# A change to a kernel

A Trainium2 kernel in raw Bass. Each change is traced through the code before it is run; then its result is given, and at the end why.

## The inputs

The reference program's inputs, by name, type and shape:

~~~text
x: float32 [16, 100, 1024]
ctx_4096: float32 [16, 361, 1024]
L0_xattn_Wq: float32 [1024, 4096]
L0_xattn_Wk: float32 [1024, 512]
L0_xattn_Wv: float32 [1024, 512]
L0_xattn_Wo: float32 [4096, 1024]
L0_ffn_c1_w: float32 [16, 1024]
L0_ffn_c2_w: float32 [3584, 16]
L0_ffn_w1: float32 [3584, 1024]
L0_ffn_w2t: float32 [3584, 1024]
~~~

## The kernel

This version passes the check below. Parts that the changes do not touch are left out, as marked.

~~~python
from contextlib import ExitStack
import concourse.bass as bass
from concourse import mybir
ALU = mybir.AluOpType
ACT = mybir.ActivationFunctionType
AX = mybir.AxisListType
F32 = mybir.dt.float32
F32R = mybir.dt.float32r
BF16 = mybir.dt.bfloat16
P = 128
EPS = 1e-5
PAIRS = ((0, 0), (0, 1), (1, 0))
# ... lines 13 to 33 left out
def keyvals(nc, sem, x, ctx, wk, wv, wq, ident, stage, xf, pair_raw, q_landed, k_dram, v_dram):
# ... lines 35 to 46 left out
    assert odd in (32, 64, 96) and rest and full % 2 == 0 and (NX // P) % 2 == 0
# ... lines 48 to 67 left out
    def sent(tile, G):
        return 16 * sum(len(rows_of(2 * g + tile // 2)) for g in range(G))
# ... lines 70 to 79 left out
    def pieces(G):
        return sum(len(xf_pieces(t)) for t in range(2 * G))
# ... lines 82 to 95 left out
    with ExitStack() as mem:
        def sb(n, shape, dt=F32):
            return mem.enter_context(nc.sbuf_tensor("kv_" + n, shape, dt))
# ... lines 99 to 287 left out
        def _(dve):
# ... lines 289 to 324 left out
            def add(to, b, part):
                dve.tensor_tensor(to, bank[:, b, :], part, ALU.add).then_inc(by_dve, 1)
# ... lines 327 to 341 left out
            def sum_b(n):
# ... lines 343 to 346 left out
                elif n == 1:
# ... lines 348 to 350 left out
                elif n == 2:
# ... lines 352 to 404 left out
def queries(nc, sem, x, wq, ident, stage, xf, pair_raw, base, first_landed, q_dram, k_dram, k_landed, scale):
    batches, rows, hidden = x.shape
    _, d, heads, _ = q_dram.shape
# ... lines 408 to 412 left out
    NS = batches // (2 * per)
# ... lines 414 to 416 left out
    ends = [s * apart + apart - 1 for s in range(NS)]
    tiles = [(s, j, i * rows, rows, x[2 * per * s + per * j + i])
             for s in range(1, NS) for j in range(2) for i in range(per)]
# ... lines 420 to 435 left out
    with ExitStack() as mem:
        def sb(n, shape, dt=F32):
            return mem.enter_context(nc.sbuf_tensor("pr_" + n, shape, dt))
# ... lines 439 to 561 left out
        def _(act):
# ... lines 563 to 570 left out
            def high_x(s, i):
                if i in (1, 3, 4, 5):
                    wait_t(act, s, {1: 1, 3: 0, 4: 2, 5: 3}[i])
                elif s:
                    act.wait_ge(xf_full, of_set[s][len(of_set[s]) // 2 - 1 if i == 0 else -1] + 1)
                if s:
                    act.wait_ge(prod, 7 * ends[s - 1] + i + 1)
# ... lines 578 to 597 left out
            for G in range(NG):
                s = work[G][0]
                for i in range(7):
# ... lines 601 to 618 left out
                    if G == ends[s] and s + 1 < NS:
# ... lines 620 to 623 left out
        def _(dve):
# ... lines 625 to 661 left out
            def add(to, b, part):
                dve.scalar_tensor_tensor(out=to[:, :], in0=bank[:, b, :width], scalar=scale, in1=part[:, :],
                                         op0=ALU.mult, op1=ALU.add).then_inc(by_dve, 1)
            def sum_w(G, n):
# ... lines 666 to 669 left out
                elif n == 1:
                    dve.wait_ge(s_made, 4 * G + 1)
                    last = dve.tensor_tensor(sf[:, 1], sf[:, 0], r[:, 0, :half, :], ALU.subtract)
                elif n == 2:
# ... lines 674 to 678 left out
            def sum_x(s, n):
# ... lines 680 to 683 left out
                elif n == 1:
                    wait_t(dve, s, 0)
                    dve.tensor_tensor(tf[:, 1], xf[:, half:, 1, :], tf[:, 0], ALU.subtract).then_inc(t_made, 1)
                elif n == 2:
# ... lines 688 to 706 left out
            for G in range(NG):
                s = work[G][0]
                for i in range(7):
# ... lines 710 to 737 left out
                    if s + 1 < NS:
                        if G == ends[s] - 1 and i in (2, 3, 5):
                            sum_x(s + 1, (2, 3, 5).index(i))
                        if G == ends[s]:
# ... lines 742 to 749 left out
def attend(nc, sem, q_dram, k_dram, v_dram, o_dram, ident, k_raw, k_landed, o_free, ahead):
# ... lines 751 to 766 left out
    spans = ((0, split), (split, cols))
    assert left * groups == P and NC * P <= 512
# ... lines 769 to 796 left out
    with ExitStack() as mem:
        def sb(n, shape, dt=F32):
            return mem.enter_context(nc.sbuf_tensor(n, shape, dt))
# ... lines 800 to 823 left out
        def tail_blocks(b, part):
            return tail[b % 2][:, part, :].rearrange("p (g c) -> p g c", g=groups)[:, :, :left]
        def pt_of(I, part):
            _, G, t = place(I)
            if t is None:
                return pt_tail[:, part, :, :]
            if t < TG // 2:
                return pt_first[:, part, :, t * P:(t + 1) * P]
            return pt_second[G % 2][:, part, :, (t - TG // 2) * P:(t - TG // 2 + 1) * P]
        @block.sync
        def _(sp):
# ... lines 835 to 861 left out
            for b in range(batches):
                more = b + 1 < batches
                if more:
# ... lines 865 to 877 left out
        def _(pool):
# ... lines 879 to 882 left out
            pool.sem_inc(o_free[0], 16)
            pool.sem_inc(o_free[1], 16)
            def split_q(G, part, h):
                at = slice(h * split, (h + 1) * split)
                if part == 0 and h == 0:
# ... lines 888 to 890 left out
                if part == 0:
# ... lines 892 to 920 left out
            for part in range(2):
                for h in range(2):
                    split_q(0, part, h)
            for k in range(NC):
                low_v(0, k)
            for I in range(N + LAG + 1):
                if I < N:
# ... lines 928 to 931 left out
                    if t is not None and t < 3 and G + 1 < NGR:
                        for part, h in (((0, 0), (0, 1)), ((1, 0),), ((1, 1),))[t]:
                            split_q(G + 1, part, h)
# ... lines 935 to 942 left out
        def _(pe):
            def turn_k(b, g):
# ... lines 945 to 949 left out
                elif g == 3:
# ... lines 951 to 979 left out
            def weigh(G, h, s):
                b, g = divmod(G, groups)
                lo, hi = spans[h]
# ... lines 983 to 1100 left out
def second_norm_and_gates(nc, sem, source, stats, keep, x1s, x1t, ident, rank, inter, c1_raw, c2_raw, landed, c1t, c2s,
# ... lines 1102 to 1104 left out
    tiles = [(a, min(P, tokens - a)) for a in range(0, tokens, P)]
# ... lines 1106 to 1113 left out
    S = len(keep)
# ... lines 1115 to 1121 left out
    with ExitStack() as mem:
        def sb(n, shape, dt=F32):
            return mem.enter_context(nc.sbuf_tensor("mid_" + n, shape, dt))
# ... lines 1125 to 1133 left out
        def columns(g):
            return tiles[zg[g][0]][0], sum(tiles[zg[g][1] - 1])
        @block.sync
        def _(sp):
            for t, (a, n) in enumerate(tiles):
                if t < len(keep):
                    continue
# ... lines 1141 to 1157 left out
        def _(dve):
            def low_part(t):
                a, n = tiles[t]
                dve.wait_ge(high, t + 1)
                dve.tensor_tensor(x1_at(1, a, a + n), turned_ps[t % B][:, :, :n],
                                  x1_at(0, a, a + n).bitcast(F32), ALU.subtract).then_inc(low, 1)
            def low_gate(r):
# ... lines 1165 to 1169 left out
                elif r < rounds:
# ... lines 1171 to 1202 left out
            for t in range(NT):
                low_part(t)
# ... lines 1205 to 1209 left out
        def _(act):
            def high_gate(r):
# ... lines 1212 to 1215 left out
                elif r < rounds:
# ... lines 1217 to 1226 left out
            def high_part(t):
                a, n = tiles[t]
                act.wait_ge(turned, t + 1)
                act.activation(x1_at(0, a, a + n), turned_ps[t % B][:, :, :n], ACT.Copy).then_inc(high, 1)
# ... lines 1231 to 1243 left out
            for t in range(NT):
                high_part(t)
# ... lines 1246 to 1252 left out
        def _(pe):
# ... lines 1254 to 1256 left out
            def turn(t):
                a, n = tiles[t]
                if t % 2 == 0:
                    pe.wait_ge(ready_act, t // 2 + 1)
                else:
                    pe.wait_ge(ready_pool, t // 2 + 1)
                if t >= B:
                    pe.wait_ge(low, t - B + 1)
                elif t == 0:
                    pe.wait_ge(g_done, rounds - 1)
                for c in range(chunks):
                    last = pe.transpose(turned_ps[t % B][:, c, :n], raw[t][:n, c * P:(c + 1) * P], ident[:n, :n])
                last.then_inc(turned, 1)
            def factors(g):
                lo, hi = columns(g)
                gate_bank(rounds + g)
                pe.wait_ge(low, zg[g][1])
                for c in range(chunks):
                    for b in range(2):
                        last = pe.matmul(banks[:, bank_of[rounds + g], :hi - lo], c1t[:, c, :], x1_at(b, lo, hi)[:, c, :],
                                         start=(c == 0 and b == 0), stop=(c == chunks - 1 and b == 1))
                last.then_inc(g_full, 1)
            pe.wait_ge(landed, 32 * len(starts))
            for r in range(rounds):
                gate_bank(r)
                for k in range(per):
                    at = banks[:, bank_of[r], k * P:(k + 1) * P]
                    if r < 2:
                        last = pe.transpose(at, c1_raw[:, (4 * r + k) * P:(4 * r + k + 1) * P], ident[:, :])
                    else:
                        last = pe.transpose(at, c2_raw[:, per * (r - 2) + k, :], ident[:, :])
                last.then_inc(g_full, 1)
            for t in range(NT):
                turn(t)
                for g in range(NZ):
                    if t == min(zg[g][1] + 1, NT - 1) and g < NZ - 1:
                        factors(g)
            factors(NZ - 1)
class SparseTiles:
    R_HIDDEN, R_DOWN, SUMS = 5, 5, 1
    def __init__(self, sem, S, groups, per, idx, keep, value, totals, w1, w2t):
        self.S, self.groups, self.tokens = S, groups, S * P
        self.idx, self.keep, self.value, self.totals, self.w1, self.w2t = idx, keep, value, totals, w1, w2t
        self.gathered = [sem(f"row_gathered{i}") for i in range(max(self.R_HIDDEN, self.R_DOWN))]
        self.done, self.clipped = sem("row_done"), sem("value_clipped")
        dots = [("in", n % S, n // S) for n in range(S * groups)]
        sums = [("out", n % S, n // S) for n in range(S * groups)]
        bodies = groups // per - 1
        self.hidden, self.body = [], [range(0)]
        for b in range(bodies):
            first = len(self.hidden)
            mine = dots[len(dots) * b // bodies:len(dots) * (b + 1) // bodies]
            assert mine[-1][2] // per <= b + 1
            self.hidden += mine
            if b:
                self.hidden += sums[self.SUMS * (b - 1):self.SUMS * b]
            self.body.append(range(first, len(self.hidden)))
        self.down = sums[self.SUMS * (bodies - 1):]
    def earlier(self, steps, k):
        return max([j for j in range(k) if steps[j][:2] == steps[k][:2]], default=None)
    def gather(self, pool, kind, s, g, row):
        return pool.indirect_dma_start(row[:, :], None, (self.w1 if kind == "in" else self.w2t)[:, :],
                                       bass.IndirectOffsetOnAxis(self.idx[:, s, g:g + 1], 0))
    def column(self, s, g):
        return self.value[:, g * self.S + s:g * self.S + s + 1]
    def dot(self, dve, s, g, row):
        return dve.tensor_tensor_reduce(row[:, :], row[:, :], self.keep[s][:, :], 1.0, 0.0, ALU.mult, ALU.add,
                                        self.column(s, g))
    def clip(self, dve, steps):
        at = self.value[:, steps[0][2] * self.S + steps[0][1]:steps[-1][2] * self.S + steps[-1][1] + 1]
        return dve.tensor_scalar(at, at, 0.0, None, ALU.max)
    def axpy(self, dve, s, g, row, total):
        return dve.scalar_tensor_tensor(out=total[:, :], in0=row[:, :], scalar=self.column(s, g), in1=total[:, :],
                                        op0=ALU.mult, op1=ALU.add)
def hidden_layer(nc, sem, w1, x1t, c2s, zs, h_dram, ident, closed, sparsity, stored, sparse, residual, raw, landed, spare,
                 ahead):
    inter, hidden = w1.shape
    chunks, blocks = hidden // P, inter // P
    pairs = blocks // 2
    skip = sparse.tokens
    tokens = x1t.shape[3]
    tiles = 4
    width = tokens // tiles
# ... lines 1340 to 1350 stand in the diff
        at, n = k * P - skip, P if k < tt - 1 else tail
        for t in range(tiles):
            lo, hi = max(at, t * width), min(at + n, (t + 1) * width)
            if lo < hi:
                parts[t].append((k, n, lo - at, hi - at, lo - t * width, hi - t * width))
    turned = sem("w1_turned")
    high, low = sem("w1_high"), sem("w1_low")
    gated, topped, compared = sem("gated"), sem("topped"), sem("compared")
    masked, step = sem("masked"), sem("mask_step")
    summed, h_out, made = sem("h_summed"), sem("h_out"), sem("keys_made")
    waited = sem("gate_waited")
    slots = sparse.R_HIDDEN
    gathered = sparse.gathered
    base_made, idx_made, dotted, clipped = sem("base_made"), sem("idx_made"), sparse.done, sparse.clipped
    totals_in = sem("totals_in")
    with ExitStack() as mem:
        def sb(n, shape, dt=F32):
            return mem.enter_context(nc.sbuf_tensor("hid_" + n, shape, dt))
        w = [sb(f"w{i}", [P, 2, chunks, P], F32R) for i in range(2)]
        top = sb("top", [P, tt * per])
        lead = [sb(f"lead{x}", [P, pair, g], BF16) for x, g in enumerate(spans)]
        keys = sb("keys", [P, sparsity])
        key_bf = sb("key_bf", [P, sparsity, most], BF16)
        equal = [sb(f"equal{x}", [P, pair, sparsity, g], BF16) for x, g in enumerate(spans)]
        mask = [[sb(f"mask{i}_{x}", [P, pair, sparsity, g], BF16) for x, g in enumerate(spans)] for i in range(2)]
        half = sb("half", [P, pair, sparsity // 2, most], BF16)
        quarter = sb("quarter", [P, pair, sparsity // 4, most], BF16)
        h = [spare[1][:, i * tokens:(i + 1) * tokens] for i in range(2)]
        base = keys[:, :sparse.groups]
        ring = [spare[2][1], spare[0], spare[1][:, 2 * tokens:2 * tokens + hidden], sb("ring3", [P, hidden]), spare[2][0]]
        lent = [max(k for k in range(len(sparse.hidden)) if k % slots == i) for i in (0, 4)]
        gate = mem.enter_context(nc.psum_tensor("gate", [P, 2, 512], F32))
        turn = mem.enter_context(nc.psum_tensor("turn", [P, 2, 512], F32))
        acc = mem.enter_context(nc.psum_tensor("hid_acc", [P, tiles, 512], F32))
        block = mem.enter_context(nc.Block())
        w1_v = w1.rearrange("(j p) n -> j p n", p=P)
        def over_pairs(eng, body):
            body(0, 0, True, True)
            with eng.Fori(0, pairs // 2 - 1) as k:
                body(2 * k + 1, 1, True, False)
                body(2 * k + 2, 0, True, False)
            body(pairs - 1, 1, False, False)
        @block.sync
        def _(sp):
            def load(j, p):
                sp.dma_start(raw[p][:, :], w1_v[bass.ds(j, 1)].rearrange("a p n -> (a p) n")).then_inc(landed[p], 16)
            def store(j, p):
                sp.wait_ge(h_out, tiles * (j + 2))
                sp.dma_start(h_dram[bass.ds(j, 1)].rearrange("a p n -> (a p) n"), h[p][:, :]).then_inc(stored[p], 16)
            for s in range(sparse.S):
                sp.dma_start(sparse.totals[s][:, :], residual[s * P:(s + 1) * P, :]).then_inc(totals_in, 16)
            with sp.Fori(0, pairs - 1) as i:
                for p in range(2):
                    sp.wait_ge(turned, 2 * (2 * i + p + 1))
                    load(2 * i + p + 2, p)
                    store(2 * i + p, p)
            sp.wait_ge(turned, 2 * (blocks - 1))
            ahead.load_weights(sp, 0)
            sp.wait_ge(turned, 2 * blocks)
            ahead.load_weights(sp, 1)
            store(blocks - 2, 0)
            sp.wait_ge(dotted, max(lent) + 1)
            for p in range(2):
                sp.wait_ge(stored[p], 16 * (blocks // 4))
            ahead.load_left(sp, 0)
            ahead.load_left(sp, 1)
            store(blocks - 1, 1)
        @block.gpsimd
        def _(pool):
            pool.iota(keys[:, :], [[-1, sparsity]], base=sparsity, channel_multiplier=0,
                      allow_small_or_imprecise_dtypes=True).then_inc(made, 1)
            pool.wait_ge(made, 1)
            pool.tensor_scalar(key_bf[:, :, :], keys[:, :].rearrange("q (c a) -> q c a", a=1).to_broadcast(
                [P, sparsity, most]), 1.0 / P, None, ALU.mult).then_inc(made, 1)
            pool.wait_ge(made, 2)
            pool.iota(base, [[sparsity, sparse.groups]], base=sparsity, channel_multiplier=0,
                      allow_small_or_imprecise_dtypes=True).then_inc(base_made, 1)
            pool.sem_inc(stored[0], 16)
            pool.sem_inc(stored[1], 16)
            pool.sem_inc(h_out, tiles)
            pool.sem_inc(summed, tiles)
            pool.sem_inc(compared, 1)
            for k, (kind, s, g) in enumerate(sparse.hidden):
                if kind == "in":
                    pool.wait_ge(idx_made, g // per + 1)
                if k >= slots:
                    pool.wait_ge(dotted, k - slots + 1)
                sparse.gather(pool, kind, s, g, ring[k % slots]).then_inc(gathered[k % slots], 16)
        @block.tensor
        def _(pe):
            def turn_w(i, p, s):
                if s == 0:
                    pe.wait_ge(landed[p], 16 * (i + 1))
                for c in range(4):
# ... lines 1445 to 1456 stand in the diff
            def close(m, p, t):
                for x, (k, n, a, b, lo, hi) in enumerate(parts[t]):
                    x_half, at = divmod(2 * k + p, spans[0])
                    last = pe.matmul(acc[:, t, lo:hi], mask[m][x_half][:n, :, :, at].rearrange("q a b -> q (a b)"),
                                     closed[:n, a:b], start=False, stop=(x == len(parts[t]) - 1))
                last.then_inc(summed, 1)
            def sums(j, p, t):
                pe.wait_ge(h_out, tiles * j + t + 1)
                for c in range(chunks):
                    for a, b in PAIRS:
                        pe.matmul(acc[:, t, :width], w[p][:, a, c, :],
                                  x1t[:, b, c, t * width:(t + 1) * width],
                                  start=(c == 0 and (a, b) == PAIRS[0]), stop=False)
            def body(i, m, more, first):
                for p in range(2):
                    j = 2 * i + p
                    another = more or p == 0
                    early = first and p == 0
# ... lines 1475 to 1512 stand in the diff
        @block.scalar
        def _(act):
            def high_part(j, p, s):
                act.wait_ge(turned, 2 * j + s + 1)
                act.activation(w[p][:, 0, 4 * s:4 * s + 4, :], turn[:, s, :].rearrange("q (c n) -> q c n", c=4),
                               ACT.Copy).then_inc(high, 1)
            def evacuate(i, p, t):
                j = 2 * i + p
                act.wait_ge(summed, tiles * (j + 1) + t + 1)
# ... lines 1522 to 1534 stand in the diff
                last.then_inc(compared, 1)
            def body(i, m, more, first):
                for p in range(2):
                    j = 2 * i + p
                    another = more or p == 0
# ... lines 1540 to 1572 stand in the diff
        @block.vector
        def _(dve):
            def low_part(j, p, s):
# ... lines 1576 to 1589 stand in the diff
                n, g = sparsity // 2, spans[x]
                dve.wait_ge(step, 4 * (2 * i + x) + 1)
                dve.tensor_tensor(half[:, :, :, :g], equal[x][:, :, :n, :], equal[x][:, :, n:, :], ALU.max).then_inc(step, 1)
            def quartered(i, x):
                n, g = sparsity // 4, spans[x]
                dve.wait_ge(step, 4 * (2 * i + x) + 2)
                dve.tensor_tensor(quarter[:, :, :, :g], half[:, :, :n, :g], half[:, :, n:, :g], ALU.max).then_inc(step, 1)
            def leading(i, x):
                dve.wait_ge(step, 4 * (2 * i + x) + 3)
                dve.tensor_reduce(lead[x][:, :, :], quarter[:, :, :, :spans[x]].rearrange("q b c a -> q b a c"), AX.X,
                                  ALU.max).then_inc(step, 1)
            def mark(i, m, x):
                dve.wait_ge(step, 4 * (2 * i + x) + 4)
                dve.tensor_tensor(mask[m][x][:, :, :, :], equal[x][:, :, :, :],
                                  lead[x][:, :, :].rearrange("q b (c a) -> q b c a", c=1).to_broadcast(
                                      [P, pair, sparsity, spans[x]]),
                                  ALU.not_equal).then_inc(masked, 1)
            def indices(i):
                at = slice(i * per, (i + 1) * per)
                for s in range(sparse.S):
                    last = dve.scalar_tensor_tensor(
                        out=sparse.idx[:, s, at].rearrange("q (b a) -> q b a", b=2),
                        in0=lead[0][:, :, 2 * s:2 * s + 2].rearrange("q a b -> q b a"), scalar=-1.0 * P,
                        in1=base[:, at].rearrange("q (b a) -> q b a", b=2), op0=ALU.mult, op1=ALU.add)
                last.then_inc(idx_made, 1)
            def sparse_step(k):
                kind, s, g = sparse.hidden[k]
                dve.wait_ge(gathered[k % slots], 16 * (k // slots + 1))
                if kind == "in":
                    sparse.dot(dve, s, g, ring[k % slots]).then_inc(dotted, 1)
                else:
                    before = sparse.earlier(sparse.hidden, k)
                    if before is None:
                        dve.wait_ge(totals_in, 16 * sparse.S)
                    else:
                        dve.wait_ge(dotted, before + 1)
                    sparse.axpy(dve, s, g, ring[k % slots], sparse.totals[s]).then_inc(dotted, 1)
            def clip(i):
                mine = [k for k in sparse.body[i] if sparse.hidden[k][0] == "in"]
                dve.wait_ge(dotted, mine[-1] + 1)
                sparse.clip(dve, [sparse.hidden[k] for k in mine]).then_inc(clipped, 1)
            def steps(some):
                for k in some:
                    sparse_step(k)
            def tree(i, m, x, between):
                keyed(i, x)
                steps(between[:1])
                halved(i, x)
                quartered(i, x)
                steps(between[1:2])
                leading(i, x)
                steps(between[2:3])
                mark(i, m, x)
# ... lines 1643 to 1688 stand in the diff
            low_part(0, 0, 0)
            low_part(0, 0, 1)
            first_pair()
            for i in range(1, pairs):
                body(i, i % 2, i + 1 < pairs)
def project_out(nc, sem, name, left, first_stored, left_stored, weights, residual, out, w_raw, l_raw, w_landed,
                l_landed, stored, beside, stats, ahead):
    chunks, _, tokens = left.shape
    cols = 512
    halves = weights.shape[1] // cols
    per = 4
    quads = chunks // per
    whole = tokens // P
    tail = tokens - whole * P
    tiles = whole + 1
    r_landed = [sem(f"{name}_r_landed{i}") for i in range(2)]
    w_high, w_low = sem(name + "_w_high"), sem(name + "_w_low")
    l_high, l_low = sem(name + "_l_high"), sem(name + "_l_low")
    used, added = sem(name + "_used"), sem(name + "_added")
    waited, waited_pool = sem(name + "_waited"), sem(name + "_waited_pool")
    waited_dve = sem(name + "_waited_dve")
    assert whole % 2 == 0 and halves * tiles % 2 == 0
    with ExitStack() as mem:
        def sb(n, shape, dt=F32):
            return mem.enter_context(nc.sbuf_tensor(f"{name}_{n}", shape, dt))
        y = [sb(f"y{i}", [P, cols]) for i in range(2)]
        w = sb("w", [P, 2, chunks, cols], F32R)
        l = [sb(f"l{i}", [P, 2, per, P], F32R) for i in range(2)]
        res = [sb(f"res{i}", [P, cols]) for i in range(2)]
        acc = [mem.enter_context(nc.psum_tensor(f"{name}_acc{i}", [P, cols], F32)) for i in range(2)]
        block = mem.enter_context(nc.Block())
        left_v = left.rearrange("(q k) d t -> q d k t", k=per)
        w_v = weights.rearrange("(q k p) n -> q p k n", k=per, p=P)
        def over_half(eng, h, pair, body):
            base = h * tiles
            pair(base)
            with eng.Fori(0, (whole - 2) // 2) as i:
                for s in (2, 3):
                    body(2 * i + s, i + (base + s) // 2, (base + s) % 2, P)
            body(whole, (base + whole) // 2, (base + whole) % 2, tail)
        def at_tile(tt, h, rows):
            return bass.ds(tt * P, rows), slice(h * cols, (h + 1) * cols)
        @block.sync
        def _(sp):
            def load_left(tt, n, u, m, rows):
                j = n[1] * quads + u
                sp.wait_ge(l_low, 2 * quads * n[0] + j + 1)
                sp.sem_inc(waited, 1)
                sp.dma_start(l_raw[j % 2][:, :, :rows],
                             left_v[m][:, :, bass.ds(tt * P, rows)]).then_inc(l_landed[j % 2], 16)
            def load_residual(tt, h, i, p, rows):
                sp.wait_ge(added, 2 * i + p + 1)
                sp.sem_inc(waited, 1)
                sp.dma_start(res[p][:rows, :], residual[at_tile(tt, h, rows)]).then_inc(r_landed[p], 16)
            for h in range(halves):
                def pair(base):
                    for m in range(quads):
                        g = h * quads + m
                        if g == 0:
                            for before, count in first_stored:
                                sp.wait_ge(before, count)
                        if g >= 2:
                            sp.wait_ge(w_low, g + 1)
                            sp.dma_start(w_raw[g % 2][:, :, :],
                                         w_v[m, :, :, h * cols:(h + 1) * cols]).then_inc(w_landed[g % 2], 16)
                        if g >= 1:
                            load_left(0, divmod(base, 2), 2 * m, m, P)
                            load_left(1, divmod(base, 2), 2 * m + 1, m, P)
                        if m == quads // 2:
                            for t in range(2):
                                load_residual(t, h, (base + t) // 2, (base + t) % 2, P)
                    if h == 0:
                        for before, count in left_stored:
                            sp.wait_ge(before, count)
                def body(tt, i, p, rows):
                    for m in range(quads):
                        load_left(tt, (i, p), m, m, rows)
                        if m == quads // 2:
                            load_residual(tt, h, i, p, rows)
                over_half(sp, h, pair, body)
            ahead(sp)
        @block.gpsimd
        def _(pool):
            pool.sem_inc(w_low, 2)
            pool.sem_inc(l_low, 2)
            pool.sem_inc(used, 2)
            pool.sem_inc(added, 2)
            for h in range(halves):
                def body(tt, i, p, rows):
                    pool.wait_ge(added, 2 * i + p + 1 + 2)
                    pool.sem_inc(waited_pool, 1)
                    pool.dma_start(out[at_tile(tt, h, rows)], y[p][:rows, :]).then_inc(stored[p], 16)
# ... lines 1781 to 1787 left out
        def _(act):
# ... lines 1789 to 1793 left out
            for h in range(halves):
# ... lines 1795 to 1805 left out
                def body(tt, i, p, rows):
# ... lines 1807 to 1810 left out
        def _(dve):
# ... lines 1812 to 1816 left out
            def add(tt, h, i, p, rows, units):
                dve.wait_ge(used, 2 + units)
                dve.wait_ge(r_landed[p], 16 * (i + 1))
                if not isinstance(i, int) or i > 0:
                    dve.wait_ge(stored[p], 16 * i)
                dve.tensor_tensor(y[p][:rows, :], acc[p][:rows, :], res[p][:rows, :], ALU.add).then_inc(added, 1)
                if stats is not None:
                    dve.wait_ge(added, 2 * i + p + 1 + 2)
                    dve.sem_inc(waited_dve, 1)
                    dve.bn_stats(stats[:rows, tt, h, :] if isinstance(tt, int)
                                 else stats[:rows, bass.ds(tt, 1), h, :].rearrange("p a n -> p (a n)"),
                                 y[p][:rows, :])
            for h in range(halves):
# ... lines 1830 to 1842 left out
                def body(tt, i, p, rows):
                    for m in range(quads):
                        low_left((i, p), m, rows)
                        if m == 1:
                            add(tt - 1, h, i + p - 1, 1 - p, P, (2 * i + p) * quads)
# ... lines 1848 to 1851 left out
        def _(pe):
# ... lines 1853 to 1861 left out
            for h in range(halves):
# ... lines 1863 to 1869 left out
                def body(tt, i, p, rows):
# ... lines 1871 to 1885 left out
def project_down(nc, sem, left, left_stored, weights, residual, out, sparse, ahead):
    chunks, _, tokens = left.shape
# ... lines 1888 to 1892 left out
    tiles = whole + 1
# ... lines 1894 to 1897 left out
    assert sum(sizes) == chunks and max(sizes) == slots_w
# ... lines 1899 to 1904 left out
    NU = len(units)
# ... lines 1906 to 1910 left out
    assert most == ahead.most
# ... lines 1912 to 1916 left out
    steps = sparse.down
# ... lines 1918 to 1924 left out
    ends = [len(steps) * sum(room[:u + 1]) // sum(room) for u in range(NU)]
    take = [(ends[u - 1] if u else 0, ends[u]) for u in range(NU)]
    with ExitStack() as mem:
        def sb(n, shape, dt=F32):
            return mem.enter_context(nc.sbuf_tensor("w2_" + n, shape, dt))
# ... lines 1930 to 1939 left out
        def _(sp):
# ... lines 1941 to 1963 left out
            for u, (q, t, g) in enumerate(units):
# ... lines 1965 to 1977 left out
                if q == 0:
                    if u in (3, 4, 5, 6):
                        load_residual(u - 3)
                    elif g == 1 and t >= 4:
# ... lines 1982 to 1990 left out
            for s in range(sparse.S):
                sp.wait_ge(consumed, past + len(steps))
# ... lines 1993 to 1996 left out
        def _(pool):
# ... lines 1998 to 2000 left out
            for k, (kind, s, g) in enumerate(steps):
# ... lines 2002 to 2031 left out
        def _(dve):
# ... lines 2033 to 2051 left out
            def sparse_step(k):
                kind, s, g = steps[k]
                row = ring[k % slots]
                dve.wait_ge(gathered[k % slots], 16 * (rows_in[k % slots] + k // slots + 1))
                before = sparse.earlier(steps, k)
# ... lines 2057 to 2081 left out
        def _(pe):
# ... lines 2083 to 2098 left out
            for u, (q, t, g) in enumerate(units):
# ... lines 2100 to 2109 left out
                elif u % PER >= 4:
# ... lines 2111 to 2114 left out
def cross_attention_and_sparse_ffn(nc, x, ctx, wq, wk, wv, wo, c1, c2, w1, w2t, out):
# ... lines 2116 to 2123 left out
    sparsity = 64
# ... lines 2125 to 2127 left out
    with ExitStack() as ctx_all:
        def sem(name):
            return ctx_all.enter_context(nc.semaphore(name))
        def sb(mem, name, shape, dt=F32, side="left"):
            return mem.enter_context(nc.sbuf_tensor(name, shape, dt, side=side))
# ... lines 2133 to 2138 left out
        S = 3
# ... lines 2140 to 2144 left out
        early_sems, early = ctx_all.enter_context(ExitStack()), []
        mem_wo = ctx_all.enter_context(ExitStack())
        with ExitStack() as mem_k:
            def early_sem(name):
                early.append(early_sems.enter_context(nc.semaphore(name)))
                return early[-1]
# ... lines 2151 to 2175 left out
        idx = sb(ctx_all, "idx", [P, S, inter // sparsity], mybir.dt.uint32)
        value = sb(ctx_all, "value", [P, S * inter // sparsity])
        keep = [sb(ctx_all, f"keep{i}", [P, hidden]) for i in range(S)]
        with ExitStack() as mem:
            gate_cleared, gate_landed = sem("gate_cleared"), sem("gate_landed")
            x1_stats = sb(mem, "x1_stats", [P, padded // P, 2, 6])
            def beside(pool):
                load_gate_weights(pool, c1, c2, c1_raw, c2_raw, gate_cleared, gate_landed)
                for used in early:
# ... lines 2185 to 2198 left out
            mem_wo.close()
            early_sems.close()
            totals = [sb(ctx_all, f"total{i}", [P, hidden], side="right") for i in range(S)]
            sparse = SparseTiles(sem, S, inter // sparsity, 2 * P // sparsity, idx, keep, value, totals, w1, w2t)
# ... lines 2203 to 2216 left out
            hidden_layer(nc, sem, w1, x1t, c2s, zs, h_dram, ident, closed, sparsity, h_stored, sparse, x1_flat,
# ... lines 2218 to 2223 left out
def kernel(**inputs):
# ... lines 2225 to 2230 left out
    for name in _INS:
        a = _np.ascontiguousarray(inputs[name])
        arrays[f"in_{name}_dram"] = a
        args.append(nc.dram_tensor(f"in_{name}_dram", a.shape, _mybir.dt.from_np(a.dtype), kind="ExternalInput").ap())
    shape = inputs['x'].shape
    args.append(nc.dram_tensor("out_0_dram", shape, _mybir.dt.from_np(_np.dtype('float32')), kind="ExternalOutput").ap())
# ... lines 2237 to 2239 left out
~~~

## The check

Each version is built for the chip and then run in the instruction-level simulator with its race detector on. The run must end, and the outputs must be finite and agree with the reference within bounds. A version can fail by a data race, a semaphore race, a deadlock, NaN or inf, wrong values, a read of memory that it has not written, or a refusal by the build. The simulator fills memory that was never written with NaN and refuses most reads of bytes that still belong to an earlier tile. The race detector takes semaphore waits and drains, with what follows from them, as order. Queue order serves between TensorE's matmuls and transposes, except in the row-tile case below; on another engine it does not order a compute instruction's write after an earlier compute instruction's read, whatever the distance. It also counts as data races, when nothing orders them, two engines on one PSUM bank and 32-partition quadrant, reads included; two matmuls from different row tiles of one tiling mode into one bank and quadrant; and two Pool instructions in which different Q7 cores both read or both write the same 16 partitions, the cores being counted from each operand's start partition. A wait on an engine's compute instruction covers its earlier compute instructions. Most reads of SBUF or PSUM bytes last written under another tensor's name are refused, padding included.

## Change 1, to the kernel above

~~~diff
--- before.py
+++ after.py
@@ -1340,11 +1340,13 @@
     tt = zs.shape[1] // P
     tail = tokens + skip - (tt - 1) * P
     per = 2 * P // sparsity
-    picks = [(a, min(4, tt - a)) for a in range(0, tt, 4)]
+    picks = [(a, min(2, tt - a)) for a in range(0, tt, 2)]
     NP = len(picks)
-    assert NP == 4
+    assert NP == 7
+    in_half = (4, 3)
+    after = ((0, 1), (2,), (3,), (4,), (5,), (6,), (), ())
     pair = per // 2
-    spans = [sum(n for _, n in picks[2 * x:2 * x + 2]) * 2 for x in range(2)]
+    spans = [sum(n for _, n in some) * 2 for some in (picks[:in_half[0]], picks[in_half[0]:])]
     most = max(spans)
     parts = [[] for _ in range(tiles)]
     for k in range(sparse.S, tt):
@@ -1445,12 +1447,13 @@
                     last = pe.transpose(turn[:, s, c * P:(c + 1) * P], raw[p][:, (4 * s + c) * P:(4 * s + c + 1) * P],
                                         ident[:, :])
                 last.then_inc(turned, 1)
-            def gates(i, k):
+            def gates(i, m, k):
                 a, n = picks[k]
-                pe.wait_ge(compared, NP * i + k + 1)
-                pe.sem_inc(waited, 1)
+                if not isinstance(i, int) or i > 0 or k > 1:
+                    pe.wait_ge(compared, NP * i + k)
+                    pe.sem_inc(waited, 1)
                 for x in range(n):
-                    last = pe.matmul(gate[:, x // 2, (x % 2) * 2 * P:(x % 2 + 1) * 2 * P],
+                    last = pe.matmul(gate[:, (m + k) % 2, x * 2 * P:(x + 1) * 2 * P],
                                      zs[:, (a + x) * P:(a + x + 1) * P], c2s[:, bass.ds(i * 2 * P, 2 * P)],
                                      start=True, stop=True)
                 last.then_inc(gated, 1)
@@ -1475,38 +1478,34 @@
                     late = first and p == 1
                     pe.wait_ge(low, 2 * j + 2)
                     if early:
+                        gates(0, 0, 0)
+                        gates(0, 0, 1)
                         for t in range(tiles):
-                            gates(0, t)
                             sums(j, p, t)
-                        turn_w(0, 1, 0)
-                        turn_w(0, 1, 1)
+                            gates(0, 0, t + 2)
+                            if t == 1:
+                                turn_w(0, 1, 0)
+                                turn_w(0, 1, 1)
+                        gates(0, 0, 6)
                         pe.wait_ge(masked, 2)
                         for t in range(tiles):
                             close(m, p, t)
-                        gates(1, 0)
+                        gates(1, 1, 0)
+                        gates(1, 1, 1)
                         continue
-                    sums(j, p, 0)
-                    if p == 0:
-                        pe.wait_ge(masked, 2 * (i + 1))
-                    close(m, p, 0)
-                    if late:
-                        gates(1, 1)
-                    if another:
-                        turn_w(i + p, 1 - p, 0)
-                    if more and not first:
-                        gates(i + 1, 2 * p)
-                    sums(j, p, 1)
-                    close(m, p, 1)
-                    if late:
-                        gates(1, 2)
-                    if another:
-                        turn_w(i + p, 1 - p, 1)
-                    sums(j, p, 2)
-                    close(m, p, 2)
-                    if more:
-                        gates(i + 1, 2 * p + 1)
-                    sums(j, p, 3)
-                    close(m, p, 3)
+                    for t in range(tiles):
+                        sums(j, p, t)
+                        if (p, t) == (0, 0):
+                            pe.wait_ge(masked, 2 * (i + 1))
+                        close(m, p, t)
+                        if another and t < 2:
+                            turn_w(i + p, 1 - p, t)
+                        if late:
+                            for k in ((2, 3), (4,), (5, 6), ())[t]:
+                                gates(1, 1, k)
+                        elif more:
+                            for k in after[4 * p + t]:
+                                gates(i + 1, 1 - m, k)
             turn_w(0, 0, 0)
             turn_w(0, 0, 1)
             over_pairs(pe, body)
@@ -1522,13 +1521,13 @@
                 if t == 0:
                     act.wait_ge(stored[p], 16 * (i + 1))
                 act.activation(h[p][:, t * width:(t + 1) * width], acc[:, t, :width], ACT.Relu).then_inc(h_out, 1)
-            def signs(i, k):
+            def signs(i, m, k):
                 a, n = picks[k]
                 x_half, at = divmod(2 * a, spans[0])
                 act.wait_ge(topped, NP * i + k + 1)
                 if not isinstance(i, int) or i > 0:
-                    act.wait_ge(masked, 2 * (i - 1) + k // 2 + 1)
-                values = gate[:, :, :].rearrange("q a (b c) -> q (a b) c", c=sparsity)
+                    act.wait_ge(masked, 2 * (i - 1) + k // in_half[0] + 1)
+                values = gate[:, (m + k) % 2, :].rearrange("q (b c) -> q b c", c=sparsity)
                 for x in range(n * per):
                     last = act.activation(equal[x_half][:, x % pair, :, at + x // pair], values[:, x, :], ACT.Sign,
                                           bias=top[:, a * per + x:a * per + x + 1])
@@ -1540,33 +1539,29 @@
                     early = first and p == 0
                     late = first and p == 1
                     if early:
-                        for k in range(NP):
-                            signs(0, k)
+                        for k in range(4):
+                            signs(0, 0, k)
+                        high_part(1, 1, 0)
+                        high_part(1, 1, 1)
+                        for k in range(4, NP):
+                            signs(0, 0, k)
+                        for t in range(tiles):
+                            evacuate(i, p, t)
+                        signs(1, 1, 0)
+                        signs(1, 1, 1)
+                        continue
                     if another:
                         act.wait_ge(summed, tiles * (j + 1))
-                    if early:
-                        high_part(j + 1, 1 - p, 0)
-                        high_part(j + 1, 1 - p, 1)
-                        for t in range(tiles):
-                            evacuate(i, p, t)
-                        signs(1, 0)
-                        continue
-                    evacuate(i, p, 0)
-                    if late:
-                        signs(1, 1)
-                    if another:
-                        high_part(j + 1, 1 - p, 0)
-                    if more and not late:
-                        signs(i + 1, 2 * p)
-                    evacuate(i, p, 1)
-                    if late:
-                        signs(1, 2)
-                    if another:
-                        high_part(j + 1, 1 - p, 1)
-                    evacuate(i, p, 2)
-                    if more:
-                        signs(i + 1, 2 * p + 1)
-                    evacuate(i, p, 3)
+                    for t in range(tiles):
+                        evacuate(i, p, t)
+                        if another and t < 2:
+                            high_part(j + 1, 1 - p, t)
+                        if late:
+                            for k in ((2, 3), (4,), (5, 6), ())[t]:
+                                signs(1, 1, k)
+                        elif more:
+                            for k in after[4 * p + t]:
+                                signs(i + 1, 1 - m, k)
             high_part(0, 0, 0)
             high_part(0, 0, 1)
             over_pairs(act, body)
@@ -1576,14 +1571,14 @@
                 dve.wait_ge(high, 2 * j + s + 1)
                 dve.tensor_tensor(w[p][:, 1, 4 * s:4 * s + 4, :], turn[:, s, :].rearrange("q (c n) -> q c n", c=4),
                                   w[p][:, 0, 4 * s:4 * s + 4, :].bitcast(F32), ALU.subtract).then_inc(low, 1)
-            def largest(i, k):
+            def largest(i, m, k):
                 a, n = picks[k]
                 g = n * per
-                values = gate[:, :, :].rearrange("q a (b c) -> q (a b) c", c=sparsity)[:, :g, :]
+                values = gate[:, (m + k) % 2, :].rearrange("q (b c) -> q b c", c=sparsity)[:, :g, :]
                 dve.wait_ge(gated, NP * i + k + 1)
                 dve.tensor_reduce(top[:, a * per:a * per + g], values, AX.X, ALU.max, negate=True).then_inc(topped, 1)
             def keyed(i, x):
-                dve.wait_ge(compared, NP * i + 2 * x + 3)
+                dve.wait_ge(compared, NP * i + sum(in_half[:x + 1]) + 1)
                 dve.tensor_tensor(equal[x][:, :, :, :], equal[x][:, :, :, :], key_bf[:, :, :spans[x]].rearrange(
                     "q (b c) a -> q b c a", b=1).to_broadcast([P, pair, sparsity, spans[x]]), ALU.add).then_inc(step, 1)
             def halved(i, x):
@@ -1643,46 +1638,45 @@
                 if x == 0:
                     indices(i)
             def first_pair():
-                for x in range(2):
-                    largest(0, 2 * x)
-                    largest(0, 2 * x + 1)
-                    tree(0, 0, x, ())
+                for k in range(4):
+                    largest(0, 0, k)
                 low_part(1, 1, 0)
                 low_part(1, 1, 1)
-                largest(1, 0)
-                largest(1, 1)
+                largest(0, 0, 4)
+                largest(0, 0, 5)
+                tree(0, 0, 0, ())
+                largest(0, 0, 6)
+                tree(0, 0, 1, ())
+                largest(1, 1, 0)
+                largest(1, 1, 1)
                 low_part(2, 0, 0)
-                largest(1, 2)
+                largest(1, 1, 2)
+                largest(1, 1, 3)
                 low_part(2, 0, 1)
+                largest(1, 1, 4)
                 tree(1, 1, 0, ())
-                largest(1, 3)
+                largest(1, 1, 5)
+                largest(1, 1, 6)
                 tree(1, 1, 1, ())
             def body(i, m, more):
                 mine = list(sparse.body[i])
-                cuts = (0, 2, 4, 9, 10, 10, len(mine)) if more else (0, 3, 6, 9, 12, 15, len(mine))
-                a, b, c, d, e, f = [mine[cuts[n]:cuts[n + 1]] for n in range(6)]
+                ends = (1, 3, 6, 8, 8, 10, 11, len(mine)) if more else (2, 4, 6, 8, 10, 12, 14, len(mine))
+                part = [mine[a:b] for a, b in zip((0,) + ends, ends)]
                 if i > 1:
                     dve.wait_ge(clipped, i - 1)
-                low_part(2 * i + 1, 1, 0)
-                if more:
-                    largest(i + 1, 0)
-                steps(a)
-                low_part(2 * i + 1, 1, 1)
-                steps(b)
-                if more:
-                    largest(i + 1, 1)
-                steps(c)
-                if more:
-                    low_part(2 * i + 2, 0, 0)
-                    largest(i + 1, 2)
-                    tree(i + 1, 1 - m, 0, d)
-                    low_part(2 * i + 2, 0, 1)
-                    steps(e)
-                    largest(i + 1, 3)
-                    tree(i + 1, 1 - m, 1, f)
-                    steps(f[3:])
-                else:
-                    steps(d + e + f)
+                for x in range(8):
+                    if x < 2:
+                        low_part(2 * i + 1, 1, x)
+                    if more:
+                        if x in (4, 5):
+                            low_part(2 * i + 2, 0, x - 4)
+                        for k in after[x]:
+                            largest(i + 1, 1 - m, k)
+                        if x == 4:
+                            tree(i + 1, 1 - m, 0, ())
+                        if x == 6:
+                            tree(i + 1, 1 - m, 1, ())
+                    steps(part[x])
                 clip(i)
             dve.wait_ge(made, 2)
             dve.wait_ge(base_made, 1)
~~~

### Trace

1. The diff, hunk by hunk.
 - Picks: two zs tiles per pick; `NP == 7`; `in_half = (4, 3)`, `after`; `spans` regrouped.
 - PE `gates`: takes `m`, writes bank `(m + k) % 2` of `gate`, and waits `compared >= NP*i + k`, with no wait for i=0, k=0 or 1.
 - PE `body`: `gates`, `turn_w`, `sums`, `close` reordered.
 - ACT `signs`: bank `(m + k) % 2`, `masked` threshold by `k // in_half[0]`; ACT `body` reordered.
 - DVE `largest`: one bank; `keyed`: new `compared` threshold; `first_pair` and `body` reordered, `ends` replaces `cuts`.

2. Shapes. `NP == 7` needs tt of 13 or 14. Old spans came from picks of four: the first two covered 8 tiles, giving 16, and the rest covered tt-8. New spans take four picks of two, again 8 tiles and 16, then tt-8 tiles. So `lead`, `equal` and `mask` keep their sizes, and `divmod(2 * a, spans[0])` sends picks 0..3 to half 0 and 4..6 to half 1, matching `k // in_half[0]`. No memory growth. Each matmul writes 256 fp32 columns, and two fill one 2 KiB bank, which fits the one-bank limit the Trainium skill's PSUM page gives.

3. Bank alternation. Number picks n = 7i + k. Since 7 is odd and m = i % 2, the bank is n % 2 throughout: n=6 is bank 0, n=7 (i=1, m=1, k=0) is bank 1, n=14 (i=2, m=0) is bank 0. Each bank is reused two picks later.

4. Reuse protection. Pool gives `pool.sem_inc(compared, 1)`, and every `signs` ends `last.then_inc(compared, 1)`. With Pool's credit counted, `signs` n brings the value to n + 2. `gates` n waits for n, meaning `signs` n-2. For n=2 that is 2, or Pool's 1 plus `signs` 0; for n=14 it is 14, or `signs` 12. Bank contents are therefore read before being overwritten. `signs` waits `topped` from `largest` on the same pick, so the two readers of a bank are ordered too.

5. Other reuse. `top` columns of pick k are rewritten by `largest(i+1, k)` after `gated`, which follows `compared` 7(i+1)+k and hence `signs(i, k)`. `equal` is rewritten by `signs(i, k)` after `masked` 2(i-1)+1 or +2, the proper `mark`. `keyed` waits 7i+5 and 7i+8, or `signs` 3 and 6 plus the credit. These close.

6. First trip for deadlock. PE issues gates 0, 1, sums 0, gates 2 (needs signs 0), sums 1, gates 3, both turns, sums 2, gates 4, sums 3, gates 5, gates 6 (needs signs 4), then `masked` 2. ACT does signs 0..3, both `high_part(1,1)`, signs 4..6. DVE does largest 0..3, both `low_part(1,1)`, largest 4, 5, tree 0, largest 6, tree 1. Gates 5 needs signs 3; keyed(0,0) needs 5, also signs 3; keyed(0,1) needs 8, signs 6. No cycle.

7. Late half and a middle trip. For j=1, gates(1,1,2) waits 9, which is signs(1,1,0), issued by ACT after its early evacuations. `low_part(2,0,1)` needs `high_part` after evacuate 1, after signs 2 and 3, whose `largest` calls come earlier on DVE. Gates(1,1,6) needs 13, signs(1,1,4), whose `masked` need is 2. At i=1, gates(2,0,0) waits 14, signs(1,1,5), done. The last pair has `more` false and issues no gates. DVE's `ends` cover all of `mine` in order. No hang shows.

8. The dropped wait. Formerly `gates(0, 0)` had `pe.wait_ge(compared, NP * i + k + 1)`, which was `compared >= 1`. No ACT increment could occur before it, since `signs` depends on gates through `gated` and `topped`; only Pool's credit could meet it, so the credit was ordered before all ACT increments. Now gates 0 and 1 go out with no wait. Question: can ACT's increments supply what the credit used to?

9. Trace without the credit. Gates 0 and 1 fill banks 0 and 1; DVE does `largest` 0 and 1; ACT does `signs(0,0,0)` and `signs(0,0,1)`, raising `compared` to 2 by ACT alone. Neither depends on gates 2. PE's next wait, gates(0,0,2), is `compared >= 2`. It can be met by Pool's 1 with `signs` 0, or by `signs` 0 and 1 with no Pool increment.

10. Is the credit ordered by something else? PE's `sums(0,0,0)` waits `h_out >= 1`, met by Pool's `pool.sem_inc(h_out, tiles)`, but that stands before `compared` in Pool's program and covers nothing after it. DVE waits `made` 2 and `base_made` 1, from iotas and a scalar op that all precede the `sem_inc` lines. ACT reaches signs 0 and 1 through `high_part`, whose `turned` comes from PE, and through `topped`. A gather follows the credit on Pool, but DVE consumes gathers only in `body`, from i=1. So nothing orders Pool's `compared` increment against ACT's first two or against the wait for 2.

11. Comparison within the code. In `project_out`, `w_low` gets 2 credits for two slots, and the first wait is `w_low >= g + 1` with g=2, or 3; two slots cannot yield 3 without the credit. Here there is one credit for two banks in flight, and the threshold 2 is within ACT's reach alone. `summed` stays clear: `evacuate` waits 5, and PE's first four closes cannot reach 5 without Pool's 4.

12. Weighing. Values stay right in either case, since any set of increments reaching n includes `signs` n-2. No data race, hang or shape fault was found. The `compared` wait at gates(0,0,2), which either of two unordered sets of increments can meet, fits the check's semaphore race and depends on no data. The remaining doubt is whether the detector reports a case whose outcome is harmless. The forecast is a semaphore race.

Verdict before the run: it fails with a semaphore race (chance of passing: 17 in 100).

### Result

The version failed with a semaphore race.

~~~text
SemaphoreRace: PE (I-31332) waits for semaphore $237 compared >= 2, which can be met by Pool (I-30406) (incremented it to 1), Activation (I-32527) (incremented it to 2) and also by Activation (I-32527) (incremented it to 2), Activation (I-32536) (incremented it to 3): on hardware the wait may pass after either.
~~~

## Trying a fix

Steps 9 and 10 found it: semaphore $237 is `compared`; PE's wait for 2 accepts Pool's credit plus Activation's I-32527, or Activation's I-32527 and I-32536 alone. A repair must order the credit before the first `signs`; one PE wait before `gates(0, 0, 0)` does.

~~~diff
--- before.py
+++ after.py
@@ -1479,4 +1479,6 @@
                     pe.wait_ge(low, 2 * j + 2)
                     if early:
+                        pe.wait_ge(compared, 1)
+                        pe.sem_inc(waited, 1)
                         gates(0, 0, 0)
                         gates(0, 0, 1)
~~~

Only Pool can meet the new wait for 1, since the first `signs` needs `gates(0, 0, 0)`. Both `signs` increments then follow the credit, and all thresholds stand. The wait also puts Pool's earlier `summed` and `h_out` credits before PE's first closes, which deleting the `compared` credit would leave unordered. Pool's credit needs nothing from PE, so no cycle arises. The remaining risk is a second fault in the reordered bodies. Chance of passing: 87 in 100.

The patched version passed the check.

The run confirms that the semaphore race is gone and that no second fault shows in the check; the patched version was not run on a chip. The wait cures the ambiguity at the cost of restoring one start wait: the first gate again waits for Pool's credit. Relaxing the condition in `gates` would not have carried it: the threshold `NP * i + k` is 0 for the first gate, and the 1 of the second gate can be met by the first `signs` as well as by Pool. The forecast errs on `h_out`: `pe.wait_ge(h_out, tiles * j + t + 1)` already orders that credit before PE's first closes. Its "must" is also too strict: ordering the credit before the second `signs` would be enough, since Activation alone could then not bring `compared` to 2 ahead of the credit.

## Why change 1 failed

The rule comes from the check and the message: a wait must not be meetable by different sets of increments that nothing orders. Before the change, `gates` waited `NP * i + k + 1` even at i=0, k=0, which put Pool's credit before every ACT increment.

A chip would not be harmed by the race: with or without the credit, reaching n takes at least `signs` n-2, which is what `gates` n needs. This is arithmetic from the code.

The trace in hindsight. The forecast of a semaphore race was right, by the right cause. Steps 8 and 9 decided it, the removed first wait and then the two increment sets that reach 2, and step 10 showed that nothing else orders the credit.

Step 11's comparison with `w_low` rested partly on left-out lines, since its other increments are not printed; the verdict did not need it. Step 12's doubt, whether an ambiguity with a harmless outcome is reported, is settled: it is. The clearing of banks, spans and deadlock in steps 2 to 7 fits the patched version, which passed with the same program order apart from one wait at the start.

To carry over. When a change drops the first wait on a semaphore that one engine pre-credits and another increments, check whether the threshold of any remaining wait can be reached by the second engine alone before that wait passes; if so, and the wait can also be met with the credit in place of one of those increments, and nothing else orders the credit, it is a semaphore race, even if the data stay safe.
